# A change to a kernel

A Trainium2 kernel in raw Bass. Each change is traced through the code before it is run; then its result is given, and at the end why.

## The inputs

From the reference program:

~~~python
kernel_name = 'mk_xattn_ffn_d2_seqx_r8_d050d2'
~~~

The reference program's inputs, by name, type and shape:

~~~text
x: float32 [16, 128, 128]
ctx_1024: float32 [16, 128, 128]
fside_BxSx4_0: float32 [16, 128, 4]
L0_xattn_Wq: float32 [1024, 128]
L0_xattn_bq: float32 [1024]
L0_xattn_Wk: float32 [1024, 128]
L0_xattn_bk: float32 [1024]
L0_xattn_Wv: float32 [1024, 128]
L0_xattn_bv: float32 [1024]
L0_xattn_Wo: float32 [128, 1024]
L0_xattn_bo: float32 [128]
L0_xattn_Wg: float32 [16, 8]
L0_xattn_bg: float32 [16]
L0_ffn_w1: float32 [512, 128]
L0_ffn_b1: float32 [512]
L0_ffn_w2: float32 [128, 512]
L0_ffn_b2: float32 [128]
L1_xattn_igate_kernel: float32 [384, 8]
L1_xattn_igate_bias: float32 [8]
L1_xattn_fgate_kernel: float32 [384, 8]
L1_xattn_fgate_bias: float32 [8]
L1_ffn_router_w: float32 [128, 16]
L1_ffn_gate_w: float32 [16, 128, 64]
L1_ffn_up_w: float32 [16, 128, 64]
L1_ffn_down_w: float32 [16, 64, 128]
L1_ffn_shared_gate_w: float32 [128, 128]
L1_ffn_shared_up_w: float32 [128, 128]
L1_ffn_shared_down_w: float32 [128, 128]
~~~

## The kernel

This version passes the check below. Parts that the changes do not touch are left out, as marked.

~~~python
from contextlib import ExitStack
import math
import concourse.bass as bass
from concourse import mybir
F32 = mybir.dt.float32
BF16 = mybir.dt.bfloat16
F16 = mybir.dt.float16
ALU = mybir.AluOpType
ACT = mybir.ActivationFunctionType
AX = mybir.AxisListType
RMAX = bass.bass_isa.ReduceOp.max
P = 128
B = 16
# ... lines 14 to 19 left out
NG = 4
# ... lines 21 to 54 left out
    def add(self, ins):
        self.n += 1
        ins.then_inc(self.sem, 1)
# ... lines 58 to 71 left out
def known(b, value):
    return isinstance(b, int) and b == value
# ... lines 74 to 144 left out
def attention_phases(nc, T, sb, scope, x_sb, ctx_sb, ctxT2, ident, identb, bnst, mv, rstd, later, steps):
    buf = dict(
# ... lines 147 to 154 left out
        beta=sb("beta", [P, B + 1, P], F32, scope),
        alpha=sb("alpha", [P, B + 1, NG], F32, scope),
        gamma=sb("gamma", [P, B + 1, NG], F32, scope),
# ... lines 158 to 169 left out
def prepare_phase(nc, T, sb, scope, x_sb, ctx_sb, ctxT2, ident, identb, bnst, mv, rstd, steps,
                  xT2, wT2, woT, kron2, spin, spun, biasT, bo_row, beta, alpha, gamma, least2,
# ... lines 172 to 259 left out
    with nc.Block() as block:
# ... lines 261 to 269 left out
        def _(act):
# ... lines 271 to 274 left out
            act.wait_ge(boxes_ready, 1)
            nc.scalar.copy(half_of_kinds(0), columns_of_places()).then_inc(kinds_ready, 1)
            def beta_out(t):
                act.wait_ge(beta_psum, t + 1)
                nc.scalar.copy(beta[:, 4 * t:4 * t + 4], psB[:, t]).then_inc(beta_ready, 1)
            beta_out(0)
            act.wait_ge(sizes_psum, 1)
            nc.scalar.activation(angle[:], sizes_bank, ACT.Ln).then_inc(angle_ready, 1)
            act.wait_ge(angle_ready, 1)
            act.wait_ge(phase_ready, 1)
            nc.scalar.activation(turned[:], angle[:], ACT.Identity, bias=phase[:, 0:1],
                                 scale=CYCLES).then_inc(angle_ready, 1)
            act.wait_ge(wider_psum, 1)
            nc.scalar.activation(wgp[:], wgp_psum, ACT.Copy, scale=G_UP).then_inc(wgp_ready, 1)
            for t in range(1, 4):
                beta_out(t)
            def evacuate(n):
                act.wait_ge(tr_psum, n + 1)
                hi, _, up = halves(n)
                nc.scalar.activation(hi, psT[:, n % 3], ACT.Copy, scale=up).then_inc(hi_ready, 1)
            def evacuate_wo(n):
                act.wait_ge(tr_psum, n + 1)
                nc.scalar.activation(woT[:, 4 * n - 56:4 * n - 52], psT[:, n % 3], ACT.Copy,
                                     scale=1.0 / W_UP).then_inc(wo_ready, 1)
            def spun_high(c):
                act.wait_ge(spun_psum, c + 1)
                if c >= 4:
                    act.wait_ge(spun_ready, c - 3)
                nc.scalar.copy(spun_hi[:, c % 4], psB[:, c % 4].rearrange("p a m -> p (a m)")
                               ).then_inc(spun_hi_ready, 1)
            for n in range(3):
                evacuate(n)
            act.wait_ge(steps["asked"], 1)
            nc.scalar.activation(rstd[:], rstd[:], ACT.Sqrt).then_inc(steps["given"], 1)
            nc.scalar.preload_act_table(ACT.Ln)
            act.wait_ge(dist_ready, 1)
            nc.scalar.activation(arg[:], arg[:], ACT.Square).then_inc(square_ready, 1)
            evacuate(3)
            act.wait_ge(clip_ready, 1)
            nc.scalar.activation(arg[:], arg[:], ACT.Ln).then_inc(log_ready, 1)
            act.wait_ge(log_ready, 1)
            nc.scalar.activation(turns[:], arg[:], ACT.Copy, scale=CYCLES).then_inc(log_ready, 1)
            nc.scalar.preload_act_table(ACT.Sin)
            act.wait_ge(lnshift_ready, 1)
            for t in range(4):
                b = 4 * t + 3
                nc.scalar.activation(xn[:, b], x_sb[:, b], ACT.Identity, bias=lnshift[:, b:b + 1],
                                     scale=rstd[:, b:b + 1]).then_inc(xn_act, 1)
            evacuate(4)
            act.wait_ge(rounds_ready, 1)
            nc.scalar.activation(angle[:], rounds[:], ACT.Sin, scale=-TURN).then_inc(spin_ready, 1)
            evacuate(5)
            act.wait_ge(frac_ready, 1)
            nc.scalar.activation(wave[:], whole[:], ACT.Sin, scale=-TURN).then_inc(wave_ready, 1)
            act.wait_ge(spin_floor, 1)
            nc.scalar.copy(spin_hi[:], angle[:]).then_inc(spin_hi_ready, 1)
            nc.scalar.preload_act_table(ACT.Exp)
            act.wait_ge(wave_ready, 1)
            nc.scalar.copy(emb2[:, 0, 0], wave[:, 0]).then_inc(emb_hi, 1)
            for n in range(6, 14):
                evacuate(n)
            evacuate_wo(14)
            evacuate_wo(15)
            for c in range(CH):
                spun_high(c)
        @block.gpsimd
        def _(pool):
            g = nc.gpsimd
            order = steps["pool"].on(pool)
            order.add(g.memset(ident[:], 0.0))
            order.add(g.memset(identb[:], 0.0))
            order.sync()
            g.affine_select(out=ident[:], in_=ident[:], compare_op=ALU.not_equal, fill=1.0,
                            base=0, pattern=[[-1, P]], channel_multiplier=1).then_inc(ident_ready, 1)
            g.affine_select(out=identb[:], in_=identb[:], compare_op=ALU.not_equal, fill=1.0,
                            base=0, pattern=[[-1, P]], channel_multiplier=1).then_inc(ident_ready, 1)
            g.memset(sizes[:], 1.0).then_inc(ones_ready, 1)
            g.memset(wide[:], 0.0).then_inc(ones_ready, 1)
            for k, name in enumerate(("L0_xattn_bq", "L0_xattn_bk", "L0_xattn_bv")):
                pool.dma_start(biases[CH * k:CH * k + CH], T[name].rearrange("(c p) -> c p", p=P)
                               ).then_inc(bias_in, 16)
            pool.dma_start(bo_in[:], T["L0_xattn_bo"].rearrange("(o n) -> o n", o=1)
                           .to_broadcast([P, P])).then_inc(bias_in, 16)
            order.add(g.memset(vx2[:, :, 0, :, DK:], 1.0))
            order.add(g.memset(vx2[:, :, 1, :, DK:], 0.0))
            pool.wait_ge(wgp_ready, 1)
            pool.wait_ge(delta_ready, 1)
            order.then(g.tensor_tensor(kron[:], wgp[:].unsqueeze(2).to_broadcast([P, H0, GN]),
                                       delta32[:].unsqueeze(1).to_broadcast([P, H0, GN]), ALU.mult))
            order.then(g.tensor_copy(kron2[:, 0], kron[:]))
            order.add(g.tensor_tensor(kron2[:, 1], kron[:], kron2[:, 0], ALU.subtract))
            pool.wait_ge(lnshift_ready, 1)
            for t in range(4):
                b = 4 * t + 2
                g.tensor_scalar(xn[:, b], x_sb[:, b], mv[:, b, 0:1], rstd[:, b:b + 1],
                                ALU.subtract, ALU.mult).then_inc(xn_pool, 1)
            pool.wait_ge(mix2_ready, 1)
            g.tensor_tensor(mixer[:], mix2[:].unsqueeze(2).to_broadcast([P, H0, HALF, TERMS]),
                            batch8[:].unsqueeze(1).unsqueeze(3).to_broadcast([P, H0, HALF, TERMS]),
                            ALU.mult).then_inc(mixer_ready, 1)
            pool.wait_ge(emb_hi, 1)
            order.add(g.tensor_tensor(emb2[:, 0, 1], wave[:, 0], emb2[:, 0, 0], ALU.subtract))
            pool.wait_ge(spin2_ready, 1)
            order.add(g.tensor_tensor(spin[:].rearrange("p (j q) m -> p j q m", j=2),
                                      spin2[:].rearrange("p (j m) -> p j m", j=2).unsqueeze(2)
                                      .to_broadcast([P, 2, HALF, P]),
                                      batch8[:].unsqueeze(1).unsqueeze(3).to_broadcast([P, 2, HALF, P]), ALU.mult))
        @block.vector
        def _(dve):
            order = steps["dve"].on(dve)
            v = nc.vector
            dve.wait_ge(ident_ready, 2)
            order.add(v.tensor_reduce(kind2[:], ident[:].rearrange("p (a t n) -> p t a n", a=2, t=2),
                                      AX.XY, ALU.add))
            order.add(v.tensor_reduce(term[:], ident[:].rearrange("p (q c) -> p c q", c=TERMS), AX.X, ALU.add))
            v.tensor_copy(repeat[:].rearrange("p g (k n) -> p g k n", n=GN),
                          ident[:].rearrange("p (g n) -> p g n", n=GN).unsqueeze(2)
                          .to_broadcast([P, NG, NG, GN])).then_inc(repeat_ready, 1)
            dve.wait_ge(box_in, 16)
            order.add(v.tensor_tensor(place[:, :, 0:2], box[:, :, 0:2], box[:, :, 2:4], ALU.add))
            order.add(v.tensor_tensor(place[:, :, 2:4], box[:, :, 2:4], box[:, :, 0:2], ALU.subtract))
            order.sync()
            order.add(v.tensor_scalar(place[:, :, 0:2], place[:, :, 0:2], 0.5, None, ALU.mult))
            order.add(v.tensor_scalar(place[:, :, 2:4], place[:, :, 2:4], 1.0, None, ALU.add))
            order.sync()
            v.engine_nop().then_inc(boxes_ready, 1)
            v.tensor_copy(half_of_kinds(1), columns_of_places()).then_inc(kinds_ready, 1)
            order.add(v.tensor_tensor(area[:], place[:, :, 2:4], place[:, :, 2:4], ALU.mult))
            dve.wait_ge(ones_ready, 2)
            order.sync()
            for part in range(NSPLIT):
                order.add(v.tensor_copy(sizes[:, :, 4 * part:4 * part + 4].rearrange("p b (t d) -> p b t d", d=2),
                                        area[:].unsqueeze(3).to_broadcast([P, B, 2, 2])))
            order.sync()
            v.engine_nop().then_inc(sizes_ready, 1)
            order.add(v.tensor_reduce(wave4[:], term[:, 0:12].rearrange("p (a f) -> p f a", a=NSPLIT),
                                      AX.X, ALU.add))
            order.add(v.tensor_reduce(fixed[:], term[:, 12:14], AX.X, ALU.add))
            order.add(v.tensor_reduce(less_spin[:], term[:, 4:8], AX.X, ALU.add, negate=True))
            order.add(v.tensor_reduce(less_mix[:], term[:, 8:12], AX.X, ALU.add, negate=True))
            order.sync()
            order.then(v.tensor_tensor(phase[:], wave4[:, 1:2], wave4[:, 3:4], ALU.add))
            v.tensor_scalar(phase[:], phase[:], 0.25, None, ALU.mult).then_inc(phase_ready, 1)
            dve.wait_ge(wgh_in, 32)
            for a, kind in enumerate((6, 2)):
                order.add(v.tensor_copy(wide[:, a, 0:12].rearrange("h (n t d) -> h n t d", n=NSPLIT, d=2),
                                        wgh[:, kind:kind + 2].unsqueeze(1).unsqueeze(3)
                                        .to_broadcast([H0, NSPLIT, 2, 2])))
            order.add(v.tensor_copy(wide[:, 0, 12:14], wgh[:, 8:9].to_broadcast([H0, 2])))
            for k in range(2):
                order.add(v.tensor_copy(wgk[:, 2 * k:2 * k + 2], wgh[:, 4 * k:4 * k + 2].unsqueeze(2)
                                        .to_broadcast([H0, 2, GN])))
            order.sync()
            v.tensor_copy(wider[:], wide[:].unsqueeze(2).to_broadcast([H0, 2, HALF, TERMS])
                          ).then_inc(wider_ready, 1)
            dve.wait_ge(picked_psum, 1)
            order.add(v.tensor_reduce(shift[:], ident[:, P // 2:], AX.X, ALU.add))
            order.then(v.tensor_tensor(picked[:], picks, kind2[:].unsqueeze(1).to_broadcast([P, NG * B * 2, 2]),
                                       ALU.mult))
            v.engine_nop().then_inc(picked_read, 1)
            order.add(v.tensor_scalar(shift[:], shift[:], COS_SHIFT - 1.0, 1.0, ALU.mult, ALU.add))
            order.then(v.tensor_reduce(own[:].rearrange("p g b u -> p (g b u)"), picked[:], AX.X, ALU.add))
            order.add(v.tensor_copy(alpha[:, 0:B], own[:, :, :, 0].rearrange("p g b -> p b g")))
            order.add(v.tensor_scalar(least2[:], shift[:], 1e-3, None, ALU.mult))
            order.then(v.reciprocal(gamma[:, 0:B], own[:, :, :, 1].rearrange("p g b -> p b g")))
            order.add(v.tensor_tensor(least2[:], least2[:], least2[:], ALU.mult))
            order.then(v.tensor_scalar(gamma[:, 0:B], gamma[:, 0:B], shift[:, 0:1], None, ALU.mult))
            dve.wait_ge(beta_ready, 1)
            for b in range(2):
                for g in range(NG):
                    order.add(v.tensor_scalar(arg[:, b, g], beta[:, b], alpha[:, b, g:g + 1], gamma[:, b, g:g + 1],
# ... lines 446 to 616 left out
def attention_loop(nc, T, sb, scope, x_sb, ctxT2, identb, ident, bnst, mv, later, steps,
                   xT2, wT2, woT, kron2, spin, spun, biasT, bo_row, beta, alpha, gamma, least2,
# ... lines 619 to 657 left out
    def made(b):
        return not (isinstance(b, int) and b >= B)
# ... lines 660 to 663 left out
    with nc.Block() as block:
# ... lines 665 to 681 left out
        def _(pool):
# ... lines 683 to 699 left out
            def slots(b, par, half):
                if par == 0:
                    low_emb(b + 1, 1)
                for u in range(UN):
                    low_gprob(b, u)
                    if known(b, 0):
                        add_bias(u)
                if par == 1 and made(b + 1):
# ... lines 708 to 710 left out
        def _(pe):
# ... lines 712 to 788 left out
            def slots(b, par, half):
                first, last = known(b, 0), known(b, B - 1)
# ... lines 791 to 857 left out
        def _(act):
# ... lines 859 to 903 left out
            def slots(b, par, half):
                first, last = known(b, 0), known(b, B - 1)
# ... lines 906 to 912 left out
                if par == 1 and made(b + 1):
# ... lines 914 to 920 left out
                if par == 0 and made(b + 2):
# ... lines 922 to 931 left out
                if par == 0 and made(b + 2):
# ... lines 933 to 935 left out
                elif par == 1 and made(b + 1):
# ... lines 937 to 939 left out
                    nc.scalar.preload_act_table(ACT.Exp)
            over_batches(nc.scalar, slots)
            nc.scalar.preload_act_table(ACT.Sqrt)
            attT_out(B - 1, 0, 0)
            attT_out(B - 1, 1, 1)
        @block.vector
        def _(dve):
            v = nc.vector
            def neg_max(b, u):
                dve.wait_ge(max_psum, UN * b + u + 1)
                after(dve, score_psum, UN * b + u - 1)
                v.tensor_reduce(negmax[:, u % 2], psM[u % 2][:], AX.X, ALU.max, negate=True).then_inc(negmax_ready, 1)
            def weigh(b, u):
                dve.wait_ge(prob_ready, UN * b + u + 1)
                dve.wait_ge(geo_psum, UN * b + u + 1)
                after(dve, gplo_ready, UN * b + u - 1)
                v.scalar_tensor_tensor(out=flat(gprob[:, u % 2]), in0=flat(psG[:]), scalar=1e-6 * G_UP,
                                       in1=flat(prob[:, u % 2]), op0=ALU.max,
                                       op1=ALU.mult).then_inc(gprob_ready, 1)
            def normalise(b, par, u):
                dve.wait_ge(pv_psum, UN * b + u + 1)
                got = psV[:].rearrange("p a m -> p (a m)")[:, 0:HG * (DK + 1)].rearrange("p (h e) -> p h e", h=HG)
                v.reciprocal(rsum[:, u % 2], got[:, :, DK]).then_inc(rsum_ready, 1)
                dve.wait_ge(rsum_ready, UN * b + u + 1)
                after(dve, attT_psum, 2 * b - 2)
                v.tensor_tensor(unit(att[:, par], u), got[:, :, 0:DK],
                                rsum[:, u % 2].unsqueeze(2).to_broadcast([P, HG, DK]),
                                ALU.mult).then_inc(att_ready, 1)
            def k_out(b, par, half, frm):
                dve.wait_ge(kp_psum, 2 * b + half + 1)
                bk = biasT[:, CH + 4 * half:CH + 4 * half + 4].unsqueeze(2).to_broadcast([P, 4, P])
                v.tensor_tensor(kT[:, par, 4 * half:4 * half + 4], aux[frm][:], bk, ALU.add).then_inc(k_ready, 1)
            def v_lo(b, par, half):
                dve.wait_ge(vhi_ready, 2 * b + half + 1)
                v.tensor_tensor(vx2[:, par, 1, 8 * half:8 * half + 8, 0:DK],
                                aux[half][:].rearrange("p a m -> p (a m)").rearrange("p (h e) -> p h e", e=DK),
                                vx2[:, par, 0, 8 * half:8 * half + 8, 0:DK], ALU.subtract).then_inc(v_ready, 1)
            def residual(b):
                dve.wait_ge(op_psum, b + 1)
                dve.wait_ge(x_biased, 4)
                v.tensor_tensor(x_sb[:, b], x_sb[:, b], aux[0][:, 0], ALU.add).then_inc(x1_ready, 1)
                dve.wait_ge(x1_ready, b + 1)
                v.bn_stats(bnst[:, b], x_sb[:, b]).then_inc(stat_ready, 1)
                v.tensor_reduce(later["rowmax"][:, b], x_sb[:, b], AX.X, ALU.max).then_inc(max_ready, 1)
            def distance(g, par):
                after(dve, turns_ready, g - 3)
                after(dve, whole_ready, g - 3)
                for n in range(NG):
                    ins = v.tensor_scalar(arg[:, par, n], beta[:, g], alpha[:, g, n:n + 1], gamma[:, g, n:n + 1],
                                          ALU.subtract, ALU.mult)
                ins.then_inc(dist_ready, 1)
            def clip(g, par):
                dve.wait_ge(square_ready, g - 1)
                v.tensor_scalar(flat(arg[:, par]), flat(arg[:, par]), least2[:, 0:1], None,
                                ALU.max).then_inc(clip_ready, 1)
            def whole_cycles(g, par):
                dve.wait_ge(log_ready, g - 1)
                after(dve, wave_ready, g - 3)
                v.tensor_scalar(flat(whole[:, par]), flat(arg[:, par]), CYCLES, ROUND, ALU.mult,
                                ALU.add).then_inc(whole_ready, 1)
            def fraction(g, par):
                dve.wait_ge(whole_ready, g - 1)
                dve.wait_ge(turns_ready, g - 1)
                v.scalar_tensor_tensor(out=flat(whole[:, par]), in0=flat(whole[:, par]), scalar=ROUND,
                                       in1=flat(turns[:, par]), op0=ALU.subtract,
                                       op1=ALU.subtract).then_inc(frac_ready, 1)
            k_out(0, 0, 0, 1)
            k_out(0, 0, 1, 1)
            neg_max(0, 0)
            neg_max(0, 1)
            def slots(b, par, half):
                first, last = known(b, 0), known(b, B - 1)
                neg_max(b, 2)
                weigh(b, 0)
                if not first:
                    normalise(b - 1, 1 - par, 2)
                neg_max(b, 3)
                v_lo(b, par, 0)
                v_lo(b, par, 1)
                weigh(b, 1)
# ... lines 1020 to 1026 stand in the diff
                if par == 1 and made(b + 1):
                    whole_cycles(b + 1, 0)
                    fraction(b + 1, 0)
                    whole_cycles(b + 2, 1)
                    fraction(b + 2, 1)
                if known(b, B - 2):
                    quantise_weights(nc, dve, steps["dve"].on(dve), later, 0)
                weigh(b, 2)
                normalise(b, par, 0)
                if not last:
                    neg_max(b + 1, 0)
                weigh(b, 3)
                if not last:
                    neg_max(b + 1, 1)
                if par == 0 and made(b + 2):
                    clip(b + 2, 0)
                    clip(b + 3, 1)
                if not last:
                    k_out(b + 1, 1 - par, 1, 0)
# ... lines 1046 to 1051 stand in the diff
            over_batches(nc.vector, slots)
            for u in (2, 3):
                normalise(B - 1, (B - 1) % 2, u)
            dve.wait_ge(stat_ready, B - 1)
            aggregate(v, steps["dve"].on(dve), mv, bnst, range(B - 1))
            residual(B - 1)
def quantise_weights(nc, dve, order, later, stage):
    v = nc.vector
    w1, w2, ws, wr = later["w1"], later["w2"], later["ws"], later["wr"]
    if stage == 0:
        dve.wait_ge(later["ffn_in"], 16 * 4)
        order.add(v.tensor_reduce(ws[:, 0:FC], w1[:], AX.X, ALU.max, apply_absolute_value=True))
        order.add(v.tensor_reduce(ws[:, FC:], w2[:], AX.XY, ALU.max, apply_absolute_value=True))
    if stage == 1:
        order.sync()
        order.then(v.tensor_scalar(ws[:], ws[:], Q_EPS, 1.0 / 127.0, ALU.max, ALU.mult))
        order.then(v.reciprocal(wr[:], ws[:]))
        for c in range(FC):
            order.add(v.tensor_scalar(w1[:, c], w1[:, c], wr[:, c:c + 1], ROUND, ALU.mult, ALU.add))
        order.add(v.tensor_scalar(w2[:], w2[:], wr[:, FC:], ROUND, ALU.mult, ALU.add))
    if stage == 2:
        order.sync()
        for w in (w1, w2):
            order.add(v.tensor_scalar(w[:], w[:], ROUND, -128.0, ALU.subtract, ALU.max))
        order.sync()
        for w, q in ((w1, later["q1"]), (w2, later["q2"])):
            v.tensor_scalar(q[:], w[:], 127.0, None, ALU.min).then_inc(later["q_ready"], 1)
def expert_halves(later):
    found = []
    for k in range(3):
        found.append((later["moe_w"][:, k].rearrange("p c d -> p (c d)"),
                      later["moe_w2"][:, k, 0].rearrange("p c d -> p (c d)"),
                      later["moe_w2"][:, k, 1].rearrange("p c d -> p (c d)")))
    found.append((later["rw"][:], later["rw2"][:, 0], later["rw2"][:, 1]))
    return found
def aggregate(v, order, mv, bnst, rows):
    for b in rows:
        order.add(v.bn_aggr(mv[:, b], bnst[:, b]))
def layernorm_all(v, steps, count, order, dve, first, bnst, mv, rstd, eps=LN_EPS):
    aggregate(v, order, mv, bnst, range(first, B))
    order.sync()
    v.tensor_scalar(rstd[:], mv[:, :, 1], eps, None, ALU.add).then_inc(steps["asked"], 1)
    dve.wait_ge(steps["given"], count)
    order.then(v.reciprocal(rstd[:], rstd[:]))
    v.scalar_tensor_tensor(out=steps["shift"][:], in0=mv[:, :, 0], scalar=-1.0, in1=rstd[:], op0=ALU.mult,
                           op1=ALU.mult).then_inc(steps["shift_ready"], 1)
ACT_XN = 1
def dve_normalises(v, steps, t, xn, x_sb, mv, rstd):
    for b in range(4 * t, 4 * t + 4 - ACT_XN):
        v.tensor_scalar(xn[:, b], x_sb[:, b], mv[:, b, 0:1], rstd[:, b:b + 1],
                        ALU.subtract, ALU.mult).then_inc(steps["dve_xn"], 1)
def act_normalises(nc, act, steps, phase, xn, x_sb, rstd):
    act.wait_ge(steps["shift_ready"], phase)
    for b in range(B):
        if b % 4 >= 4 - ACT_XN:
            nc.scalar.activation(xn[:, b], x_sb[:, b], ACT.Identity, bias=steps["shift"][:, b:b + 1],
                                 scale=rstd[:, b:b + 1]).then_inc(steps["act_xn"], 1)
def wait_normalised(pe, steps, phase, t):
    groups = B // 4 * (phase - 1) + t + 1
    pe.wait_ge(steps["dve_xn"], (4 - ACT_XN) * groups)
    pe.wait_ge(steps["act_xn"], ACT_XN * groups)
def stack_parts(eng, dest, halves, order, sem):
    for c in range(GH1):
        for a in range(2):
            row = HW1 * (2 * c + a)
            for s, part in enumerate(order):
                at = 64 * a + HW1 * s
                eng.dma_start(dest[at:at + HW1, c], halves[row:row + HW1, part]).then_inc(sem, 16)
def ffn_phase(nc, sb, scope, x_sb, ctxT2, ident, identb, bnst, mv, rstd, steps, later, ahead):
    TG = 4
    NT = B // TG
    BY_ACT = (2, 2, 2, FC)
    def sem(name):
        return scope.enter_context(nc.semaphore(name))
    q1, q2, b1, b2, ws, q_ready = (later[k] for k in ("q1", "q2", "b1", "b2", "ws", "q_ready"))
    q1T = sb("q1T", [P, FC, P], BF16, scope)
    q2T = sb("q2T", [P, FC, P], BF16, scope)
    sc1 = sb("sc1", [P, FC], F32, scope)
    rc1 = sb("rc1", [P, FC], F32, scope)
    sc2 = sb("sc2", [P, 2], F32, scope)
# ... lines 1132 to 2018 left out
~~~

## The check

Each version is built for the chip and then run in the instruction-level simulator with its race detector on. The run must end, and the outputs must be finite and agree with the reference within bounds. A version can fail by a data race, a semaphore race, a deadlock, NaN or inf, wrong values, a read of memory that it has not written, or a refusal by the build. The simulator fills memory that was never written with NaN and refuses most reads of bytes that still belong to an earlier tile.

## Change 1, to the kernel above

~~~diff
--- before.py
+++ after.py
@@ -1020,7 +1020,8 @@
                 if not first:
                     normalise(b - 1, 1 - par, 3)
                 if par == 0 and made(b + 2):
-                    distance(b + 2, 0)
+                    if known(b, 0):
+                        distance(b + 2, 0)
                     distance(b + 3, 1)
                 if not last:
                     k_out(b + 1, 1 - par, 0, 0)
@@ -1046,6 +1047,8 @@
                 normalise(b, par, 1)
                 if not first:
                     residual(b - 1)
+                if par == 1 and made(b + 3):
+                    distance(b + 3, 0)
                 if known(b, B - 2):
                     quantise_weights(nc, dve, steps["dve"].on(dve), later, 1)
                     quantise_weights(nc, dve, steps["dve"].on(dve), later, 2)
~~~

### Trace

1. Hunk 1 puts `distance(b + 2, 0)` under `known(b, 0)`; `distance(b + 3, 1)` stays. Hunk 2 adds, after `residual(b - 1)`, `distance(b + 3, 0)` for `par == 1 and made(b + 3)`. Touched: `arg[:, 0]`, reads of `beta`, `alpha`, `gamma`, waits on `turns_ready` and `whole_ready`, increments of `dist_ready`.

2. Is every g from 2 to 15 still produced once and in order? At b=0 the calls are g=2 and g=3. The end of b=1 gives g=4, b=2 gives g=5, the end of b=3 gives g=6, and b=4 gives g=7. Near the end, b=11 gives g=14 and b=12 gives g=15. Each call increments once, so `dist_ready` after g is still g-1. The numbering agrees with `dve.wait_ge(square_ready, g - 1)` in `clip`.

3. Does the earlier write of `arg[:, 0]` overtake its old readers? For g=4, `distance` executes `after(dve, turns_ready, g - 3)` and `after(dve, whole_ready, g - 3)`, both 1. The old contents are g=2, whose `turns_ready` and `whole_ready` counts are g-1=1. At b=1 DVE issues `whole_cycles(2, 0)` and `fraction(2, 0)` before the new call. `whole_cycles` waits `log_ready` at 1, and `fraction` waits `turns_ready` at 1. ACT's in-place Square and Ln precede `log_ready`. For g=8 at the end of b=5 the waits are 5, matching the last readers of g=6. The overwrite is ordered by completion counts, not by DVE queue order.

4. Can the new waits block for ever? The value `turns_ready` >= b for g=b+3 was already demanded by `fraction(b + 1, 0)` in the same slot. `whole_ready` >= b was demanded there also. Neither wait asks for progress beyond what DVE has already needed. The earlier increment only raises `dist_ready` sooner; the ACT wait lines are left out, but a greater-or-equal wait for g-1 cannot be met before g is written, since the order of g is kept.

5. Does a consumer of half 1 get confused by the changed pairing? At b=2 only g=5 is computed, after g=4 at the end of b=1, so reaching 4 still means both halves are ready. `clip(4, 0)` and `clip(5, 1)` still come later in b=2, behind `square_ready` at 3 and 4. The four `tensor_scalar` writes of one `distance` carry one increment on the last. VectorE's queue is strict FIFO, and the form is the same as before.

6. What happens at the boundary? `made(b)` is `not (isinstance(b, int) and b >= B)`, so a runtime b always gives true. `known(b, 0)` and `known(b, B - 2)` show static ends; the body of `over_batches` is left out. If the runtime pairs run from 2 to 13, the last odd trip b=13 calls `distance(16, 0)`. With static numbers `made(16)` would be false.

7. Is g=16 out of bounds? The tensors are `beta` [P, B + 1, P], `alpha` and `gamma` [P, B + 1, NG], so index 16 is the last row and lies inside each. Its waits are 13 and 13, the counts of g=14, met in b=13. The write lands in `arg[:, 0]` after g=14's readers, and no later `clip` or `whole_cycles` asks for g=16. The extra increment takes `dist_ready` to 15, beyond g=15's 14.

8. Who writes row 16? The printed writers are `beta[:, 4 * t:4 * t + 4]` for t=0..3, `alpha[:, 0:B]` and `gamma[:, 0:B]`, covering rows 0 to 15. No printed line fills row 16. A large part of the prepare phase after the first `arg` computation is left out, so a fill there is neither shown nor excluded. The slices `0:B` separate a deliberate spare row from the data, and no printed old `distance` trip needs it (the largest is 12+3=15). If it is unfilled, the simulator's NaN memory is read at b=13. This remains the open point.

9. Are operands and lifetime sound? The new call repeats an existing VectorE form, on SBUF tensors and per-partition scalars. It sits before `quantise_weights` stage 1, which is static b=14 with par 0, so the two never share a slot.

10. Counts, ordering and progress hold for g=2 to 15. The riskiest new access is the read of row 16 in the last runtime trip. The B + 1 shape closes its bounds, and its result is unused; its initial contents rest on left-out lines. The forecast is a pass, with an unwritten read as the main alternative.

Verdict before the run: it passes the check (chance of passing: 66 in 100).

### Result

The version read memory that it had not written, or went out of bounds.

~~~text
RuntimeError: Attempt to read data for sbuf tensor beta (id: 36) accessed memory that's uninitialized
~~~

## Trying a fix

Step 8 already found this: the uninitialized read of `beta` in the message is row 16, read by `distance(16, 0)` at b=13. The repair must fill that row, and likewise row 16 of `alpha` and `gamma`, before the loop, keeping the earlier call.

~~~diff
--- before.py
+++ after.py
@@ -344,4 +344,7 @@
             order.add(g.memset(ident[:], 0.0))
             order.add(g.memset(identb[:], 0.0))
+            order.add(g.memset(beta[:, B], 0.0))
+            order.add(g.memset(alpha[:, B], 0.0))
+            order.add(g.memset(gamma[:, B], 0.0))
             order.sync()
             g.affine_select(out=ident[:], in_=ident[:], compare_op=ALU.not_equal, fill=1.0,
~~~

The three memsets finish before Pool's `order.sync()`, and `ident_ready` at 2 carries that order to DVE, so `distance(16, 0)` reads zeros and writes a finite, unused result. Rows 0 to 15 are other bytes, and no space is added. The extra `dist_ready` increment to 15 follows the wait of `fraction(15, 1)`. The main risk left is an ordering rule in left-out ACT lines that the first fault hid. Chance of passing: 84 in 100.

The patched version passed the check.

The pass confirms that row B was the unwritten one, which also bears out b=13, stated by the try though `over_batches` is left out; the patched version was not run on a chip. The patch only quiets the check: `distance(16, 0)` still runs and its result is dropped. It keeps the whole change. No run tested the `alpha` and `gamma` lines alone. That the memsets have finished when `order.sync()` lets Pool go on rests on the body of `sync`, which is left out. A guard that stops g=16 would be another place.

## Why change 1 failed

The rule comes from the check's statement: a version can fail by a read of memory that it has not written; for this VectorE read of `beta` it did not matter that the result is unused. Before the change the largest runtime index was 12 + 3 = 15, the last row that the printed writers fill. `made` tests only Python ints, so it does not stop the new call in the last odd trip.

On a chip the read would take whatever bytes lie there, inside the allocation, and the result would be dropped: only the checker objects, by the code.

The trace in hindsight. Step 8 found the place and then let it go. It states that the printed writers cover "rows 0 to 15" and that "no printed old `distance` trip needs it", yet calls it "the open point". Step 10 then let the forecast of a pass rest on left-out lines. Step 8's own facts spoke against that: the passing code had no printed reader for which to fill the row, and the diff adds a reader and no writer. Step 10 also leaned on "its result is unused", which does not matter to a checker that refuses the read itself.

Step 8's remark that the `0:B` slices show a "deliberate spare row" shows space, not contents. Steps 2, 3 and 7 hold on recount: the waits of g = 16 are 13 and 13, and `dist_ready` ends at 15. The patched version leaves these counts as they were.

To carry over. When a software-pipelined stage is moved earlier by a trip, work out the largest runtime index it now reaches where the guard tests only Python ints, and find the line that writes that row; a spare row in the shape gives bounds, not contents.
